# A change to a kernel

A Trainium2 kernel in raw Bass. Each change is traced through the code before it is run; then its result is given, and at the end why.

## The inputs

From the reference program:

~~~python
kernel_name = 'mk_cond_seq_d4_seqx_r4_7df1fe'
~~~

The reference program's inputs, by name, type and shape:

~~~text
x: float32 [4, 512, 512]
itok_B_17_1546: int32 [4]
itok_B_1_2: int32 [4]
_lenS: int32 [4]
L0_cond_Wq: float32 [512, 512]
L0_cond_Wk: float32 [512, 512]
L0_cond_Wv: float32 [512, 512]
L0_cond_Wp: float32 [512, 512]
L0_cond_bp: float32 [512]
L0_cond_cW1: float32 [512, 2048]
L0_cond_cb1: float32 [2048]
L0_cond_cW2: float32 [2048, 512]
L0_cond_cb2: float32 [512]
L0_cond_mW1: float32 [1024, 2048]
L0_cond_mb1: float32 [2048]
L0_cond_mW2: float32 [2048, 512]
L0_cond_mb2: float32 [512]
L1_cond_W_down: float32 [3, 512, 256]
L1_cond_b_down: float32 [3, 256]
L1_cond_W_up: float32 [3, 256, 512]
L1_cond_b_up: float32 [3, 512]
L1_cond_gamma: float32 [3, 512]
L1_cond_beta: float32 [3, 512]
L2_cond_Wq: float32 [512, 512]
L2_cond_Wk: float32 [512, 512]
L2_cond_Wv: float32 [512, 512]
L2_cond_Wp: float32 [512, 512]
L2_cond_bp: float32 [512]
L2_cond_cW1: float32 [512, 2048]
L2_cond_cb1: float32 [2048]
L2_cond_cW2: float32 [2048, 512]
L2_cond_cb2: float32 [512]
L2_cond_mW1: float32 [1024, 2048]
L2_cond_mb1: float32 [2048]
L2_cond_mW2: float32 [2048, 512]
L2_cond_mb2: float32 [512]
L3_cond_W_down: float32 [3, 512, 256]
L3_cond_b_down: float32 [3, 256]
L3_cond_W_up: float32 [3, 256, 512]
L3_cond_b_up: float32 [3, 512]
L3_cond_ln_w: float32 [3, 512]
L3_cond_ln_b: float32 [3, 512]
~~~

## The kernel

This version passes the check below. Parts that the changes do not touch are left out, as marked.

~~~python
from contextlib import ExitStack
import numpy as np
import concourse.bass as bass
from concourse import mybir
F32, F32R, I32 = mybir.dt.float32, mybir.dt.float32r, mybir.dt.int32
ACT, ALU, AX = mybir.ActivationFunctionType, mybir.AluOpType, mybir.AxisListType
P = 128
D = 512
T = 512
KT = D // P
HID = 2048
HC = 256
MC = HC // P
CH = HID // HC
BATCHES, GROUP, LAYERS, ROLES = 4, 2, 2, 3
ROUNDS = LAYERS * BATCHES // GROUP
EPS = 1e-5
SCALE = float(D) ** -0.5
PIECE = 1024
BLK = 256
STAGE_BLOCKS = 7
A11, A12, S1, S2, A22, S3, S4 = range(7)
UP_AT = {A11: 0, A12: 1, S1: 2, S2: 3, S3: 4, A22: 5, S4: 6}
DOWN_AT = {A11: 0, S1: 1, S2: 2, A12: 3, S3: 4, A22: 5, S4: 6}
PARTS = {"A": ((0, 4), (4, 3)), "C": ((0, 4), (4, 3)), "D": ((0, 3), (3, 4))}
PAIR_PARTS = ((0, 2, 1), (6, 1, 1), (3, 2, 2), (2, 2, 2))
PAIR_RING_GROUP = (4, 11, 14, 4)
BP, CB1, CB2, MB1, MB2 = 0, KT, KT + HID // P, 2 * KT + HID // P, 2 * KT + 2 * HID // P
NVEC = 3 * KT + 2 * HID // P
BD, BU, GA, BE = 0, MC, MC + KT, MC + 2 * KT
NAVEC = MC + 3 * KT
FOLDS = 2 * LAYERS
N_FOLD = 4 * FOLDS
SLOTS = 2 * CH
LASTS = (CH - 1, SLOTS - 1)
PAIRS = CH // 2 - 1
M_Y0, M_V0, M_S0, M_Y1, M_V1, M_T0, M_S1 = range(0, 28, KT)
M_O0, M_T1, M_O1 = (28, 29, 34, 35), 30, (36, 37, 38, 39)
M_ATT = 40
S_Y0, S_V0, S_Y1, S_V1, S_P0, S_P1 = range(0, 24, KT)
S_ATT = 24
Q1, Q5, Q6, Q2, Q7, Q4, Q3 = range(7)
PRODUCTS = 7
WEIGHT = {Q1: A11, Q2: A12, Q5: S1, Q6: S2, Q4: A22, Q7: S3, Q3: S4}
BANK = {Q1: 0, Q6: 0, Q7: 0, Q4: 0, Q5: 1, Q2: 2, Q3: 3}
FRESH = (Q1, Q5)
COPY_P1, COPY_P5, COPY_U2 = range(3)
C22, C12 = range(2)
UP_ORDER = ((Q5, Q1, Q6, Q2, Q7, Q4, Q3), (Q1, Q5, Q6, Q2, Q7, Q4, Q3), (Q1, Q5, Q6, Q2, Q3, Q7, Q4), (Q5, Q1, Q6, Q2, Q3, Q7, Q4))
def up_order(n):
    return 0 if n == CH - 1 else 1 if n == SLOTS - 1 else 3 if 1 < n < CH else 2
DOWN_ORDER = ((Q1, Q5, Q6, Q3, Q7, Q4, Q2), (Q1, Q5, Q6, Q3, Q7, Q2, Q4))
PAIR_ORDER = (Q1, Q5, Q3, Q6, Q7, Q4, Q2)
DRAIN = {Q1: (0, 0), Q2: (0, 0), Q5: (1, 2), Q6: (1, 0), Q3: (1, 0), Q7: (1, 2), Q4: (0, 2)}
LAST_DRAIN = {(0, 0): Q2, (0, 2): Q4, (1, 0): Q3, (1, 2): Q7}
FIRST_DRAIN = (Q1, Q5, Q6, Q4)
PAIR_LAST_DRAIN = {(0, 0): Q2, (0, 2): Q4, (1, 0): Q6, (1, 2): Q7}
PAIR_FIRST_DRAIN = (Q1, Q5, Q3, Q4)
RING_GROUP = {("A", 0): 0, ("C", 0): 4, ("A", 1): 8, ("C", 1): 11, ("D", 0): 11, ("D", 1): 14}
RING_D = 14
RING = 18
def ring_of(part):
    at = {}
    for q, block in WEIGHT.items():
        pos = (DOWN_AT if part == "D" else UP_AT)[block]
        for group, (first, n) in enumerate(PARTS[part]):
            if first <= pos < first + n:
                at[q] = RING_GROUP[part, group] + pos - first
    return at
PAIR_GROUP, RING_E = {}, {}
for pair_q, pair_block in WEIGHT.items():
    for pair_g, (pair_first, pair_n, pair_step) in enumerate(PAIR_PARTS):
        pair_pos = range(pair_first, pair_first + pair_n * pair_step, pair_step)
        if DOWN_AT[pair_block] in pair_pos:
            PAIR_GROUP[pair_q] = pair_g
            RING_E[pair_q] = PAIR_RING_GROUP[pair_g] + 2 * pair_pos.index(DOWN_AT[pair_block])
RING_A, RING_C, RING_DQ = ring_of("A"), ring_of("C"), ring_of("D")
B11, B21, T1, B22, T2, T3, T4 = range(7)
HI_AT = {B11: 0, B21: 2, T1: 4, B22: 6, T2: 16, T3: 20, T4: 24}
LO_AT = {B11: 8, B21: 10, T1: 12, B22: 14, T2: 18, T3: 22, T4: 26}
OPERAND = {Q1: B11, Q5: T1, Q6: T2, Q2: B21, Q7: T3, Q4: T4, Q3: B22}
XTILES = 28
BUILT = {B11: 1, B21: 2, T1: 3, B22: 4, T2: 5, T3: 6, T4: 7}
BUILDS = 7
HID_AT = {B11: 0, B21: 1, T2: 2, B22: 3, T1: 4, T4: 4, T3: 5}
HID_RAW = {B11: 0, B21: 1, B22: 3, T1: 0, T3: 2, T2: 3, T4: 1}
HID_TILES = 6
HID_SPLIT = (B11, T1, B22, T3, B21, T2, T4)
HID_SUMS = (T1, T3, T2, T4)
PAIR_PH = {B11: 0, T1: 2, B22: 4}
PAIR_VC = {T2: (0, 2), T3: (4, 6), B21: (8, 10), T4: (12, 14)}
RAW_ODD_AT = 16
PAIR_SPLIT = ((B11, 0), (B11, 1), (T1, 0), (T1, 1), (B22, 0), (B21, 0), (B22, 1), (T3, 0), (B21, 1), (T2, 0), (T3, 1), (T2, 1),
              (T4, 0), (T4, 1))
PAIR_SUMS = ((T1, 0), (T1, 1), (T3, 0), (T2, 0), (T3, 1), (T2, 1), (T4, 0), (T4, 1))
CMS_T = {T1: 2, T2: 3, T3: 4, T4: 5}
B12 = 7
ATT_BUILT = {B11: 1, B21: 2, B12: 4, T1: 5, B22: 7, T2: 8, T3: 9, T4: 10}
ATT_BUILDS = 10
ATT_T = {T1: 1, T3: 2, T2: 3, T4: 4}
T_STEPS = 5
PLAIN_PRODUCTS = 6
PLAIN_DONE = (1, 2, 5, 6)
BANK8 = {Q1: 0, Q5: 1, Q2: 2, Q6: 3, Q7: 4, Q4: 5, Q3: 6}
ORDER8 = ((Q1, Q5, Q2, Q6, Q7, Q4, Q3), (Q1, Q2, Q5, Q3, Q6, Q7, Q4))
C11_8, U2_8, U2P5_8, C12_8, U3_8, C22_8, C21_8 = range(1, 8)
def paired(n):
    return n < 2 * PAIRS
def seven(n):
    return CH <= n < SLOTS - 1
def amid(n):
    return 0 < n < CH - 1 or CH < n < SLOTS - 1
def counts(per_slot):
    before, total = [], 0
    for n in range(SLOTS):
        before.append(total)
        total += per_slot(n)
    return before, total
PROD_BEFORE, ROUND_PRODUCTS = counts(lambda n: PLAIN_PRODUCTS if n == 0 else 2 * PRODUCTS if n == CH else PRODUCTS)
SNAP_BEFORE, ROUND_SNAPS = counts(lambda n: 0 if n == 0 else 1 if n == CH else 3)
COMB_BEFORE, ROUND_COMBS = counts(lambda n: 0 if n == 0 else 7 if n == CH else 2)
DOWN_BEFORE, ROUND_DOWNS = counts(
    lambda n: PRODUCTS * (n % 2 == 0) if paired(n) else PRODUCTS if seven(n) else GROUP * KT)
HID_BEFORE, ROUND_HIDDEN = counts(lambda n: 2 * PRODUCTS * (n % 2 == 0) if paired(n) else PRODUCTS if seven(n) else 4)
PAIR_HSUMS = PAIRS * len(PAIR_SUMS)
ROUND_HSUMS = PAIR_HSUMS + len(HID_SUMS) * (SLOTS - 1 - CH)
SPLIT = ((0, 2, 3, 1), (0, 3, 1, 2))
def split_order(n):
    return SPLIT[n in LASTS]
def weight_stream():
    ops, pieces = [], []
    def plain(r, name, at):
        pieces.append(((r, name), at))
        ops.append((r, name))
    def staged_up(r, n):
        pieces.append(((r, "A", n), 0))
        if n >= CH:
            pieces.append(((r, "C", n), 1))
    def up(r, n, group):
        if group == 0:
            staged_up(r, n)
        for part in "A" if n < CH else "AC":
            ops.append((r, part, n, group))
    def down(r, n):
        pieces.append(((r, "D", n), 2))
        ops.append((r, "D", n))
    def pair_first(r, n):
        pieces.append(((r, "E", n), 1))
        ops.append((r, "E", n, 0))
    def seven_down(r, n, group):
        if group == 0:
            pieces.append(((r, "D", n), 2))
        ops.append((r, "D", n, group))
    def adapter_down(r):
        plain(r, "d0", 0)
        plain(r, "d1", 1)
    for r in range(ROUNDS):
        if r == 0:
            for name, at in (("A0", 1), ("A1", 2), ("U0", 0), ("U1", 1)):
                plain(r, name, at)
        plain(r, "P", 0)
        up(r, 1, 0)
        ops.append((r, "A", 1, 1))
        for n in range(1, CH - 1):
            if n % 2 == 0:
                ops.append((r, "E", n - 1, 3))
            if n > 1:
                ops.append((r, "A", n, 1))
            if n % 2:
                pair_first(r, n)
                ops.append((r, "E", n, 1))
            up(r, n + 1, 0)
            if n % 2:
                ops.append((r, "E", n, 2))
        ops.append((r, "A", CH - 1, 1))
        down(r, CH - 2)
        staged_up(r, CH)
        ops.append((r, "A", CH, 0))
        down(r, CH - 1)
        ops += [(r, "C", CH, 0), (r, "A", CH, 1), (r, "C", CH, 1)]
        up(r, CH + 1, 0)
        for n in range(CH + 1, SLOTS):
            seven_down(r, n - 1, 0)
            ops.append((r, "A", n, 1))
            seven_down(r, n - 1, 1)
            ops.append((r, "C", n, 1))
            if n + 1 < SLOTS:
                up(r, n + 1, 0)
        adapter_down(r)
        down(r, SLOTS - 1)
        plain(r, "u0", 2)
        plain(r, "u1", 0)
        if r + 1 < ROUNDS:
            for name, at in (("A0", 1), ("A1", 2), ("U0", 0), ("U1", 1)):
                plain(r + 1, name, at)
    return ops, pieces
OPS, PIECES = weight_stream()
W_AT = {key: N_FOLD + n + 1 for n, key in enumerate(OPS)}
STAGE_OF = dict(PIECES)
LAST_OP = {}
for op_key in OPS:
    LAST_OP[op_key[:3]] = W_AT[op_key]
STAGE_NTH, STAGE_FREE = {}, {}
stage_held, stage_loads = [[], [], []], [0, 0, 0]
for piece_key, stage_at in PIECES:
    both = (stage_at, stage_at + 1) if piece_key[1] == "E" else (stage_at,)
    stage_loads[stage_at] += 1
    STAGE_NTH[piece_key] = stage_loads[stage_at]
    STAGE_FREE[piece_key] = max(LAST_OP[stage_held[at][-1]] if stage_held[at] else N_FOLD for at in both)
    for at in both:
        stage_held[at].append(piece_key)
PIECES_READY = []
for prep_n in range(1, SLOTS):
    PIECES_READY.append(("A", prep_n))
    if prep_n % 2 and paired(prep_n):
        PIECES_READY.append(("E", prep_n))
    if prep_n >= CH:
        PIECES_READY.append(("C", prep_n))
        if seven(prep_n - 1):
            PIECES_READY.append(("D", prep_n - 1))
PIECE_AT = {piece: n for n, piece in enumerate(p for p in PIECES_READY if p[0] != "E")}
COPIES = {"A": 7, "C": 7, "D": 4, "E": 7}
EARLY = (3, 5)
BATCHES_READY, READY_IN = {}, {}
for prep_layer in range(LAYERS):
    prep_left = list(PIECES_READY)
    for prep_n in range(-len(EARLY) if prep_layer == 0 else 0, SLOTS):
        prep_size = EARLY[prep_n] if prep_n < 0 else 2 if prep_n < CH else 3
        BATCHES_READY[prep_layer, prep_n], prep_left = prep_left[:prep_size], prep_left[prep_size:]
        for piece in BATCHES_READY[prep_layer, prep_n]:
            READY_IN[prep_layer, piece] = prep_n
def batch_count(layer, n, per_piece):
    return sum(per_piece(kind) for before in range(layer + 1) for kind, _ in BATCHES_READY.get((before, n), ()))
PLAIN_RING = {"P": 4, "A0": 0, "A1": 4, "U0": 8, "U1": 14, "d0": 0, "d1": 4, "u0": 8, "u1": 14}
def build(nc, x_t, codes, roles, fold_w, cms_w, mod_w, ada_w, vecs, avecs, out):
    folded = nc.dram_tensor("folded", (FOLDS, 2, P, PIECE), F32, kind="Internal").ap()
    ready_w = nc.dram_tensor("ready_w", (LAYERS, len(PIECE_AT), STAGE_BLOCKS, P, BLK), F32, kind="Internal").ap()
    ready_pair = nc.dram_tensor("ready_pair", (LAYERS, PAIRS, STAGE_BLOCKS, P, 2 * BLK), F32, kind="Internal").ap()
    x_mid = nc.dram_tensor("x_mid", (2, P, GROUP, KT, T), F32, kind="Internal").ap()
    ctx = ExitStack()
    with ctx:
        cursor = [1152]
        def place(name, shape, dt=F32, at=None):
            size = 4
            for n in shape[1:]:
                size *= n
            if at is None:
                at = cursor[0]
                cursor[0] = (at + size + 31) // 32 * 32
            return nc.alloc_sbuf_tensor_at(name, shape, dt, offset=at)
        def sem(name):
            return ctx.enter_context(nc.semaphore(name))
        tile_bytes = 4 * T
        xa_at = cursor[0]
        xa = place("xa", [P, XTILES, T], F32R)
        vc_at = cursor[0]
        vc = place("vc", [P, XTILES, T], F32R)
        raw_odd = place("raw_odd", [P, KT, T], F32, at=vc_at + RAW_ODD_AT * tile_bytes)
        pc = place("pc", [P, GROUP, KT, T], F32, at=vc_at + HI_AT[T3] * tile_bytes)
        ph_at = cursor[0]
        ph_hi, ph_lo = (place(f"ph_{n}", [P, HID_TILES, T], F32R) for n in ("hi", "lo"))
        lsum = place("lsum", [P, GROUP, T], F32, at=ph_at + HID_AT[T1] * tile_bytes)
        raw = place("raw", [P, KT, T])
        snap = place("snap", [P, 1, T])
        stage_at = cursor[0]
        stage = [place(f"stage{n}", [P, STAGE_BLOCKS, BLK]) for n in range(3)]
        stage_pair = place("stage_pair", [P, STAGE_BLOCKS, 2 * BLK], F32, at=stage_at + 4 * STAGE_BLOCKS * BLK)
        fold_staging = place("fold_staging", [P, 4, PIECE], F32, at=stage_at)
        xs = place("xs", [P, GROUP, KT, T])
        ring = place("ring", [P, 2, RING * BLK], F32R)
        ident = place("ident", [P, P])
        mean_w = place("mean_w", [P, P], F32R)
        mean_f = place("mean_f", [P, P])
        vec = place("vec", [P, LAYERS, NVEC])
        avec = place("avec", [P, LAYERS * BATCHES, NAVEC])
        cbias = place("cbias", [P, LAYERS * BATCHES, KT])
        code_i = place("code_i", [P, BATCHES], I32)
        code_f = place("code_f", [P, BATCHES])
        role_sb = place("role_sb", [1, BATCHES], I32)
        feat_i = place("feat_i", [P, KT], I32)
        feat_f = place("feat_f", [P, KT])
        hot = place("hot", [P, BATCHES, KT])
        eps = place("eps", [P, 1])
        smax = place("smax", [P, GROUP * KT])
        nmax = place("nmax", [P, GROUP * KT])
        rsum = place("rsum", [P, GROUP * KT])
        rinv = place("rinv", [P, GROUP * KT])
        bank = [ctx.enter_context(nc.psum_tensor(f"bank{i}", [P, 512], F32)) for i in range(4)]
        pair = [ctx.enter_context(nc.psum_tensor(f"bank{i}{i + 1}", [P, 2, 512], F32)) for i in (4, 6)]
        bank += [two[:, j, :] for two in pair for j in range(2)]
        stage_in = [sem(f"stage_in{n}") for n in range(3)]
        w_hi, w_lo = sem("w_hi"), sem("w_lo")
        copied, summed_once, prepared = ({n: sem(f"{name}{n + len(EARLY)}") for n in range(-len(EARLY), SLOTS - 1)}
                                         for name in ("copied", "summed_once", "prepared"))
        fold_in = [sem(f"fold_in{i}") for i in range(4)]
        fold_done, fold_raw = sem("fold_done"), sem("fold_raw")
        fold_out = [sem("fold_out0"), sem("fold_out1")]
        x_in, x_early, x_res, x_kept = (sem(n) for n in ("x_in", "x_early", "x_res", "x_kept"))
        small_in, role_in, avec_in = sem("small_in"), sem("role_in"), sem("avec_in")
        const_ready, iota_ready, code_ready, hot_ready, cbias_ready = (
            sem(n) for n in ("const_ready", "iota_ready", "code_ready", "hot_ready", "cbias_ready"))
        att_done, at_hi, at_lo = sem("att_done"), sem("at_hi"), sem("at_lo")
        smax_done, nmax_ready, exp_done, rinv_done, p_ready = (
            sem(n) for n in ("smax_done", "nmax_ready", "exp_done", "rinv_done", "p_ready"))
        x_hi, x_lo = sem("x_hi"), sem("x_lo")
        attn_f, attn_t, attn_hi, attn_lo = (sem(n) for n in ("attn_f", "attn_t", "attn_hi", "attn_lo"))
        cms_t, cms_hi, cms_lo = (sem(n) for n in ("cms_t", "cms_hi", "cms_lo"))
        prod_done, down_done, snapped, combined, gelu_done, h_hi, h_lo, added = (
            sem(n) for n in ("prod_done", "down_done", "snapped", "combined", "gelu_done", "h_hi", "h_lo", "added"))
        hid_sum = sem("hid_sum")
        res_added = [sem(f"res_added{b}") for b in range(GROUP)]
        z_ready, z_hi, z_lo = (sem(n) for n in ("z_ready", "z_hi", "z_lo"))
        ada_done, ada_raw, ada_hi, ada_lo, ada_added = (
            sem(n) for n in ("ada_done", "ada_raw", "ada_hi", "ada_lo", "ada_added"))
        sum_step, ls_hi_ready, ls_lo_ready, stat_done, centred, squared, std_ready, rstd_ready, scaled, x_final = (
            sem(n) for n in ("sum_step", "ls_hi_ready", "ls_lo_ready", "stat_done", "centred", "squared",
                             "std_ready", "rstd_ready", "scaled", "x_final"))
        out_done = sem("out_done")
        def f32(ap):
            return ap.bitcast(F32)
        def half_hi(t, b, k):
            return t[:, 4 * b + k, :]
        def half_lo(t, b, k):
            return t[:, 8 + 4 * b + k, :]
        def yp_hi(k):
            return xa[:, HI_AT[T3] + k, :]
        def yp_lo(k):
            return xa[:, HI_AT[T3] + KT + k, :]
        def ls_hi(b):
            return xa[:, HI_AT[T2] + b, :]
        def ls_lo(b):
            return xa[:, LO_AT[T2] + b, :]
        def block_hi(t, block, j=0, n=2):
            return t[:, HI_AT[block] + j:HI_AT[block] + j + n, :]
        def block_lo(t, block, j=0, n=2):
            return t[:, LO_AT[block] + j:LO_AT[block] + j + n, :]
        FOLD_ORDER = (0, 2, 1, 3)
        def fold_piece(f, q):
            half, k = q // 2, 2 * (q % 2)
            if f % 2 == 0:
                return [vc[:, 8 * h + 4 * half + k:8 * h + 4 * half + k + 2, :] for h in range(2)]
            if half == 0:
                return [xa[:, HI_AT[T3] + KT * h + k:HI_AT[T3] + KT * h + k + 2, :] for h in range(2)]
            return [ph_hi[:, k:k + 2, :], ph_lo[:, k:k + 2, :]]
        def fold_stage(n):
            return fold_staging[:, n, :].rearrange("p (k n) -> p k n", k=2)
        def staged(key):
            if key[1] == "E":
                first, n, step = PAIR_PARTS[key[3]]
                return stage_pair[:, first:first + (n - 1) * step + 1:step, :]
            first, n = PARTS[key[1]][key[3]] if len(key) == 4 else (0, 4)
            return stage[STAGE_OF[key[:3]]][:, first:first + n, :]
        def plain_down_ring(n):
            return PAIR_RING_GROUP[0] if n == CH - 2 else RING_D
        def ring_part(key, h):
            if key[1] == "E":
                at, n = PAIR_RING_GROUP[key[3]], PAIR_PARTS[key[3]][1]
                return ring[:, h, at * BLK:(at + 2 * n) * BLK].rearrange("p (k n) -> p k n", k=n)
            if len(key) == 4:
                at, n = RING_GROUP[key[1], key[3]], PARTS[key[1]][key[3]][1]
            else:
                at, n = plain_down_ring(key[2]) if key[1] == "D" else PLAIN_RING[key[1]], 4
            return ring[:, h, at * BLK:(at + n) * BLK].rearrange("p (k n) -> p k n", k=n)
        def ready_piece(layer, kind, n):
            if kind == "E":
                return ready_pair[layer, n // 2, :, :, :]
            return ready_w[layer, PIECE_AT[kind, n], :, :, :]
        def batch_in(r, n):
            layer = 0 if r == 0 else r // 2 + 1 if r % 2 else LAYERS
            return layer if BATCHES_READY.get((layer, n)) else None
        def plain_down_at(r, n, b, m):
            return r * ROUND_DOWNS + DOWN_BEFORE[n] + b * KT + m + 1
        def seven_down_at(r, n, q):
            return r * ROUND_DOWNS + DOWN_BEFORE[n] + DOWN_ORDER[n + 1 in LASTS].index(q) + 1
        def pair_down_at(r, i, q):
            return r * ROUND_DOWNS + DOWN_BEFORE[2 * i] + PAIR_ORDER.index(q) + 1
        def pair_split_at(r, i, blk, j):
            return r * ROUND_HIDDEN + HID_BEFORE[2 * i] + PAIR_SPLIT.index((blk, j)) + 1
        def pair_sum_at(r, i, blk, j):
            return r * ROUND_HSUMS + i * len(PAIR_SUMS) + PAIR_SUMS.index((blk, j)) + 1
        def added_at(r, n, b, m):
            if paired(n):
                return pair_down_at(r, n // 2, PAIR_LAST_DRAIN[b, m // 2 * 2])
            return seven_down_at(r, n, LAST_DRAIN[b, m // 2 * 2]) if seven(n) else plain_down_at(r, n, b, m)
        def down_at(r, n, b):
            return plain_down_at(r, n, b, KT - 1)
        def down_end(r, n):
            return r * ROUND_DOWNS + DOWN_BEFORE[n] + (PRODUCTS if seven(n) else GROUP * KT)
        def prod_at(r, n, q):
            return r * ROUND_PRODUCTS + PROD_BEFORE[n] + UP_ORDER[up_order(n)].index(q) + 1
        def plain_at(r, tile):
            return r * ROUND_PRODUCTS + PLAIN_DONE[tile]
        def prod8_at(r, part, q):
            return r * ROUND_PRODUCTS + PROD_BEFORE[CH] + PRODUCTS * part + ORDER8[part].index(q) + 1
        def snap_at_(r, n, which):
            return r * ROUND_SNAPS + SNAP_BEFORE[n] + which + 1
        def comb_at(r, n, which):
            return r * ROUND_COMBS + COMB_BEFORE[n] + (1 - which if amid(n) else which) + 1
        def comb8_at(r, which):
            return r * ROUND_COMBS + COMB_BEFORE[CH] + which
        def hidden_at(r, n, tile):
            return r * ROUND_HIDDEN + HID_BEFORE[n] + split_order(n).index(tile) + 1
        def operand_at(r, n, blk):
            return r * ROUND_HIDDEN + HID_BEFORE[n] + HID_SPLIT.index(blk) + 1
        def raw_free(r, n, tile):
            i = n // 2 - 1
            if n < CH - 1:
                return pair_split_at(r, i, *((T4, T2) if n % 2 else (T1, T3))[tile // 2:][:1], tile % 2)
            if seven(n - 1):
                return operand_at(r, n - 1, (T1, T4, T3, T2)[tile])
            return hidden_at(r, n - 1, tile)
        def raw_summed(r, n, tile):
            i = n // 2 - 1
            if n % 2:
                return pair_sum_at(r, i, T4, tile % 2)
            return pair_sum_at(r, i, T2, tile % 2) if tile < 2 else 0
        def raw_of(n):
            return raw_odd if n % 2 and paired(n) else raw
        def pair_hi(blk, j):
            return ph_hi[:, PAIR_PH[blk] + j, :] if blk in PAIR_PH else vc[:, PAIR_VC[blk][0] + j, :]
        def pair_lo(blk, j):
            return ph_lo[:, PAIR_PH[blk] + j, :] if blk in PAIR_PH else vc[:, PAIR_VC[blk][1] + j, :]
        def pair_raw(blk, j):
            return {B11: raw, T1: raw, T3: raw}.get(blk, raw_odd)[:, {B11: 0, T1: 0, T3: 2, B21: 0, T4: 0, B22: 2, T2: 2}[blk] + j, :]
        PAIR_TILE = {B11: (0, 1), B21: (0, 1), B22: (2, 3)}
        def hsum_at(r, n, blk):
            return r * ROUND_HSUMS + PAIR_HSUMS + len(HID_SUMS) * (n - CH) + HID_SUMS.index(blk) + 1
        def gelu_at(r, n, tile):
            order = (0, 1, 2, 3) if n == 0 else (0, 2, 3, 1) if amid(n) or n == CH else (0, 3, 1, 2)
            return (r * SLOTS + n) * 4 + order.index(tile) + 1
        block = ctx.enter_context(nc.Block())
        @block.sync
        def _(sp):
            def load(key, src):
                at = STAGE_OF[key]
                sp.wait_ge(w_lo, STAGE_FREE[key])
                sp.dma_start(stage[at][:, 0:4, :].rearrange("p k n -> p (k n)"), src).then_inc(stage_in[at], 16)
            def load_ready(key):
                layer, at = key[0] // 2, STAGE_OF[key]
                to = stage_pair if key[1] == "E" else stage[at]
                n = READY_IN[layer, key[1:]]
                sp.wait_ge(w_lo, STAGE_FREE[key])
                sp.wait_ge(prepared[n], 16 * batch_count(layer, n, lambda kind: 2))
                sp.dma_start(to[:, :, :], ready_piece(layer, *key[1:]).rearrange("b p n -> p b n")).then_inc(stage_in[at], 16)
            def prepare(layer, slot):
                under = ((A11, 0, 0), (A12, 0, 1), (S4, 0, 1), (S1, 1, 0), (S3, 1, 0), (S2, 1, 1), (A22, 1, 1))
                for kind, n in BATCHES_READY[layer, slot]:
                    to = ready_piece(layer, kind, n)
                    if n < CH:
                        piece = cms_w[2 * (layer * CH + n) + (kind == "E"), :, :]
                    else:
                        piece = mod_w[3 * (layer * CH + n - CH) + "ACD".index(kind), :, :]
                    if kind == "D":
                        halves = piece.rearrange("p (k m n) -> p k m n", k=2, m=2)
                        for first, last, m in ((A11, A12, 0), (S1, S2, 1), (S3, A22, 1)):
                            first, last = DOWN_AT[first], DOWN_AT[last]
                            sp.dma_start(to[first:last + 1:last - first, :, :].rearrange("b p n -> p b n"),
                                         halves[:, :, m, :]).then_inc(copied[slot], 16)
                        sp.dma_start(to[DOWN_AT[S4], :, :], halves[:, 1, 0, :]).then_inc(copied[slot], 16)
                    elif kind == "E":
                        chunks = cms_w[2 * (layer * CH + n - 1) + 1, :, :], piece
                        for block, m, k in under:
                            sp.dma_start(to[DOWN_AT[block], :, :].rearrange("p (k n) -> p k n", k=2),
                                         chunks[k].rearrange("p (k m n) -> p k m n", k=2, m=2)[:, :, m, :]).then_inc(copied[slot], 16)
                    else:
                        halves = piece.rearrange("p (k m n) -> p k m n", k=4, m=2)
                        for block, m, k in under:
                            sp.dma_start(to[UP_AT[block], :, :].rearrange("p (k n) -> p k n", k=2),
                                         halves[:, 2 * k:2 * k + 2, m, :]).then_inc(copied[slot], 16)
            def load_attend(r):
                layer = r // 2
                for w, names in enumerate((("A0", "A1"), ("U0", "U1"))):
                    sp.wait_ge(fold_out[w], layer * 16 + 16)
                    for q, name in enumerate(names):
                        load((r, name), folded[2 * layer + w, q, :, :])
            def load_up(r, n, part="A"):
                load_ready((r, part, n))
            def load_down(r, n):
                layer = r // 2
                if n < CH:
                    load((r, "D", n), cms_w[2 * (layer * CH + n) + 1, :, :])
                elif seven(n):
                    load_ready((r, "D", n))
                else:
                    load((r, "D", n), mod_w[3 * (layer * CH + n - CH) + 2, :, :])
            def load_pair(r, n):
                load_ready((r, "E", n))
            def load_ada(r, b, q):
                role = sp.value_load(role_sb[0:1, (r % 2) * GROUP + b:(r % 2) * GROUP + b + 1], min_val=0, max_val=ROLES - 1)
                src = ada_w[bass.ds(((r // 2) * ROLES + role) * 2 + q, 1), :, :].rearrange("a p n -> (a p) n")
                load((r, "du"[q] + str(b)), src)
            def keep_x(r):
                to = x_mid[r] if r < 2 else out[r - 2]
                done = x_kept if r < 2 else out_done
                for n in range(GROUP * KT):
                    sp.wait_ge(x_final, r * GROUP * KT + n + 1)
                    sp.dma_start(to[:, n // KT, n % KT, :], xs[:, n // KT, n % KT, :]).then_inc(done, 16)
            for q in range(N_FOLD):
                if q >= 4:
                    sp.wait_ge(w_lo, q - 3)
                sp.dma_start(fold_staging[:, q % 4, :], fold_w[q - q % 4 + FOLD_ORDER[q % 4]]).then_inc(fold_in[q % 4], 16)
            sp.wait_ge(role_in, 16)
            load_attend(0)
            for r in range(ROUNDS):
                load((r, "P"), cms_w[2 * (r // 2) * CH, :, :])
                if r == 0:
                    sp.wait_ge(fold_out[1], 16 * LAYERS)
                    prepare(0, -2)
                load_up(r, 1)
                load_pair(r, 1)
                if r == 0:
                    prepare(0, -1)
                if r:
                    keep_x(r - 1)
                    if r - 1 < 2:
                        sp.wait_ge(x_kept, 16 * GROUP * KT * r)
                    else:
                        sp.wait_ge(out_done, 16 * GROUP * KT)
                    sp.dma_start(xs[:, :, :, :], x_t[1] if r == 1 else x_mid[r - 2]).then_inc(x_res, 16)
                for n in range(1, SLOTS):
                    if batch_in(r, n - 1) is not None:
                        prepare(batch_in(r, n - 1), n - 1)
                    if n + 1 < SLOTS:
                        load_up(r, n + 1)
                    else:
                        load_ada(r, 0, 0)
                        load_ada(r, 1, 0)
                    if n >= CH:
                        load_down(r, n)
                    if CH <= n + 1 < SLOTS:
                        load_up(r, n + 1, "C")
                    if n < CH and not paired(n):
                        load_down(r, n)
                    elif n % 2 == 0 and paired(n):
                        load_pair(r, n + 1)
                load_ada(r, 0, 1)
                load_ada(r, 1, 1)
                if r + 1 < ROUNDS:
                    sp.wait_ge(prod_done, prod_at(r, SLOTS - 1, Q3))
                    sp.dma_start(pc[:, :, :, :], x_t[1] if r == 0 else x_mid[r - 1]).then_inc(x_early, 16)
                    load_attend(r + 1)
            keep_x(ROUNDS - 1)
            sp.wait_ge(out_done, 16 * 2 * GROUP * KT)
        @block.gpsimd
        def _(pool):
            pool.memset(ident[:, :], 0.0).then_inc(iota_ready, 1)
            pool.memset(mean_f[:, :], 1.0 / D)
            pool.memset(eps[:, :], EPS)
            pool.iota(feat_i[:, :], pattern=[[P, KT]], base=0, channel_multiplier=1).then_inc(iota_ready, 1)
            pool.wait_ge(iota_ready, 1)
            pool.affine_select(out=ident[:, :], in_=ident[:, :], compare_op=ALU.not_equal, fill=1.0,
                               base=0, pattern=[[-1, P]], channel_multiplier=1).then_inc(const_ready, 1)
            pool.dma_start(role_sb[:, :], roles).then_inc(role_in, 16)
            pool.dma_start(vec[:, :, :], vecs).then_inc(small_in, 16)
            pool.dma_start(code_i[:, :], codes.to_broadcast((P, BATCHES))).then_inc(small_in, 16)
            pool.wait_ge(role_in, 16)
            for n in range(BATCHES):
                role = pool.value_load(role_sb[0:1, n:n + 1], min_val=0, max_val=ROLES - 1)
                for layer in range(LAYERS):
                    pool.dma_start(avec[:, BATCHES * layer + n, :],
                                  avecs[bass.ds(role + ROLES * layer, 1), :, :].rearrange("a p n -> (a p) n")).then_inc(avec_in, 16)
            def rows(w, block):
                return w[block, :, :].rearrange("(g q) n -> g (q n)", q=2048 // w.shape[2])
            def sum_once(layer, slot):
                pool.wait_ge(copied[slot], 16 * batch_count(layer, slot, COPIES.get))
                for kind, n in BATCHES_READY[layer, slot]:
                    w, at = ready_piece(layer, kind, n), UP_AT if kind in ("A", "C") else DOWN_AT
                    for block, more in ((S1, A22), (S3, A11), (S4, A22)):
                        pool.dma_start(rows(w, at[block]), rows(w, at[more]), accum_op=ALU.add, max_dma_last_dim=8192).then_inc(summed_once[slot], 16)
            def sum_twice(layer, slot):
                pool.wait_ge(summed_once[slot], 16 * batch_count(layer, slot, lambda kind: 3))
                for kind, n in BATCHES_READY[layer, slot]:
                    w, at = ready_piece(layer, kind, n), UP_AT if kind in ("A", "C") else DOWN_AT
                    for block in (S2, S4):
                        pool.dma_start(rows(w, at[block]), rows(w, at[S3]), accum_op=ALU.add, max_dma_last_dim=8192).then_inc(prepared[slot], 16)
            def sum_ahead(r, n):
                for step, before in ((sum_twice, 2), (sum_once, 1)):
                    if n >= before and batch_in(r, n - before) is not None:
                        step(batch_in(r, n - before), n - before)
            def hidden_sum(r, n, blk):
                if blk == T1:
                    pool.wait_ge(gelu_done, gelu_at(r, n, 2))
                    pool.wait_ge(h_lo, operand_at(r, n, B11))
                    pool.tensor_tensor(raw[:, 0, :], raw[:, 0, :], raw[:, 2, :], ALU.subtract).then_inc(hid_sum, 1)
                elif blk == T3:
                    pool.wait_ge(gelu_done, gelu_at(r, n, 3))
                    pool.wait_ge(hid_sum, hsum_at(r, n, T1))
                    pool.tensor_tensor(raw[:, 2, :], raw[:, 3, :], raw[:, 2, :], ALU.subtract).then_inc(hid_sum, 1)
                elif blk == T2:
                    pool.wait_ge(h_lo, operand_at(r, n, B22))
                    pool.wait_ge(hid_sum, hsum_at(r, n, T3))
                    pool.tensor_tensor(raw[:, 3, :], raw[:, 0, :], raw[:, 3, :], ALU.add).then_inc(hid_sum, 1)
                else:
                    pool.wait_ge(h_lo, operand_at(r, n, B21))
                    pool.wait_ge(hid_sum, hsum_at(r, n, T2))
                    pool.tensor_tensor(raw[:, 1, :], raw[:, 3, :], raw[:, 1, :], ALU.subtract).then_inc(hid_sum, 1)
            def pair_sum(r, i, blk, j):
                c = 2 * i
                if blk == T1:
                    pool.wait_ge(gelu_done, gelu_at(r, c, 2 + j))
                    pool.wait_ge(h_lo, pair_split_at(r, i, B11, j))
                    pool.tensor_tensor(raw[:, j, :], raw[:, j, :], raw[:, 2 + j, :], ALU.subtract).then_inc(hid_sum, 1)
                elif blk == T3:
                    pool.wait_ge(gelu_done, gelu_at(r, c + 1, 2 + j))
                    pool.wait_ge(hid_sum, pair_sum_at(r, i, T1, j))
                    pool.tensor_tensor(raw[:, 2 + j, :], raw_odd[:, 2 + j, :], raw[:, 2 + j, :], ALU.subtract).then_inc(hid_sum, 1)
                elif blk == T2:
                    pool.wait_ge(h_lo, pair_split_at(r, i, B22, j))
                    pool.wait_ge(hid_sum, pair_sum_at(r, i, T3, j))
                    pool.tensor_tensor(raw_odd[:, 2 + j, :], raw[:, j, :], raw_odd[:, 2 + j, :], ALU.add).then_inc(hid_sum, 1)
                else:
                    pool.wait_ge(h_lo, pair_split_at(r, i, B21, j))
                    pool.wait_ge(hid_sum, pair_sum_at(r, i, T2, j))
                    pool.tensor_tensor(raw_odd[:, j, :], raw_odd[:, 2 + j, :], raw_odd[:, j, :], ALU.subtract).then_inc(hid_sum, 1)
            def residual(r, b):
                if b == 0:
                    if r == 0:
                        pool.wait_ge(x_in, 16)
                    else:
                        pool.wait_ge(x_res, 16 * r)
                pool.wait_ge(added, added_at(r, CH - 1, b, KT - 1))
                pool.dma_start(xs[:, b, :, :], pc[:, b, :, :], accum_op=ALU.add).then_inc(res_added[b], 16)
            for early in range(-len(EARLY), 0):
                sum_once(0, early)
                sum_twice(0, early)
            for r in range(ROUNDS):
                for n in range(1, CH):
                    i = n // 2
                    if n % 2 and paired(n):
                        pair_sum(r, i, T1, 0)
                        pair_sum(r, i, T1, 1)
                        sum_ahead(r, n)
                        for j in range(2):
                            pair_sum(r, i, T3, j)
                            pair_sum(r, i, T2, j)
                    elif n % 2 == 0:
                        pair_sum(r, i - 1, T4, 0)
                        pair_sum(r, i - 1, T4, 1)
                        sum_ahead(r, n)
                    else:
                        sum_ahead(r, n)
                residual(r, 0)
                for n in range(CH, SLOTS):
                    if n > CH:
                        hidden_sum(r, n - 1, T4)
                    else:
                        residual(r, 1)
                    sum_ahead(r, n)
                    if n < SLOTS - 1:
                        hidden_sum(r, n, T1)
                        hidden_sum(r, n, T3)
                        hidden_sum(r, n, T2)
        @block.tensor
        def _(pe):
            def tile(dst, parts, done_sem, ready=None, start=True):
                last = len(parts) - 1
                for n, (lh, ll, rh, rl) in enumerate(parts):
                    if ready:
                        ready(n)
                    pe.matmul(dst, lh, rh, start=start and n == 0, stop=False, skip_group_check=not start)
                    pe.matmul(dst, lh, rl, start=False, stop=False, skip_group_check=not start)
                    done = pe.matmul(dst, ll, rh, start=False, stop=n == last, skip_group_check=not start)
                if done_sem is not None:
                    done.then_inc(done_sem, 1)
            def plain_w(name, lo, hi):
                at = PLAIN_RING[name] * BLK
                return ring[:, 0, at + lo:at + hi], ring[:, 1, at + lo:at + hi]
            def fold(f):
                def operand(half, k):
                    hi, lo = fold_piece(f, 2 * half + k // 2)
                    return hi[:, k % 2, :], lo[:, k % 2, :]
                for m in range(KT):
                    if f >= 2:
                        pe.wait_ge(fold_raw, 4 * (f - 2) + m + 1)
                    parts = []
                    for k in range(KT):
                        lh, ll = operand(0, k)
                        parts.append((lh[:, m * P:(m + 1) * P], ll[:, m * P:(m + 1) * P], *operand(1, k)))
                    tile(bank[4 * (f % 2) + m][:, :], parts, fold_done,
                         (lambda k: pe.wait_ge(w_lo, 4 * f + 2 + k // 2 * 2)) if m == 0 else None)
            def project_y(b, m, dst):
                tile(dst, [(*plain_w(f"A{k // 2}", (k % 2) * D + m * P, (k % 2) * D + (m + 1) * P),
                            half_hi(xa, b, k), half_lo(xa, b, k)) for k in range(KT)], att_done)
            def project_v(b, m, dst):
                tile(dst, [(half_hi(xa, b, k)[:, m * P:(m + 1) * P], half_lo(xa, b, k)[:, m * P:(m + 1) * P],
                            *plain_w(f"U{k // 2}", (k % 2) * D, (k % 2 + 1) * D)) for k in range(KT)], att_done)
            def scores(b, m, dst):
                tile(dst, [(yp_hi(k)[:, m * P:(m + 1) * P], yp_lo(k)[:, m * P:(m + 1) * P],
                            half_hi(xa, b, k), half_lo(xa, b, k)) for k in range(KT)], att_done)
            def transposed(b, j, dst):
                for i in range(KT):
                    done = pe.transpose(dst[:, i * P:(i + 1) * P], pc[:, b, i, j * P:(j + 1) * P], ident[:, :])
                done.then_inc(att_done, 1)
            def attended(b, m, dst, p_hi, p_lo, ready=None):
                tile(dst, [(half_hi(vc, b, k)[:, m * P:(m + 1) * P], half_lo(vc, b, k)[:, m * P:(m + 1) * P],
                            p_hi(k), p_lo(k)) for k in range(KT)], att_done, ready)
            def stat(dst, b):
                pe.matmul(dst, mean_w[:, :], ls_hi(b), start=True, stop=False)
                pe.matmul(dst, mean_w[:, :], ls_lo(b), start=False, stop=True).then_inc(stat_done, 1)
            def norm_stat(r, what, banks):
                for b in range(GROUP):
                    pe.wait_ge(ls_lo_ready, r * 4 + (2 * what + b + 1))
                    stat(bank[banks[b]][:, :], b)
            V0_BANKS = (6, 7, 4, 5)
            def attend(r):
                before = r - 1
                s0, e0 = r * S_ATT, r * GROUP * KT
                pe.wait_ge(w_lo, W_AT[r, "A1"])
                pe.wait_ge(x_lo, 4 * r + 2)
                for m in range(KT):
                    if r == 0:
                        pe.wait_ge(fold_raw, 8 + m + 1)
                    else:
                        pe.wait_ge(ada_added, before * GROUP * KT + KT + m + 1)
                    project_y(0, m, bank[m][:, :])
                if r:
                    norm_stat(before, 0, (4, 5))
                pe.wait_ge(w_lo, W_AT[r, "U1"])
                for m in range(KT):
                    if r == 0:
                        pe.wait_ge(fold_raw, 12 + KT)
                    elif m >= 2:
                        pe.wait_ge(centred, before * GROUP * KT + (m - 1) * KT)
                    project_v(0, m, bank[V0_BANKS[m]][:, :])
                pe.wait_ge(at_lo, s0 + S_Y0 + KT)
                for m in range(KT):
                    scores(0, m, bank[m][:, :])
                if r:
                    pe.wait_ge(at_lo, s0 + S_V0 + 2)
                    norm_stat(before, 1, (6, 7))
                pe.wait_ge(x_lo, 4 * r + 4)
                pe.wait_ge(at_lo, s0 + S_V0 + KT)
                for m in range(KT):
                    if r and m >= 2:
                        pe.wait_ge(std_ready, before * GROUP + (m - 1))
                    project_y(1, m, bank[4 + m][:, :])
                for m in range(KT):
                    pe.wait_ge(exp_done, e0 + m + 1)
                    project_v(1, m, bank[m][:, :])
                pe.wait_ge(p_ready, e0 + KT)
                for m in range(KT):
                    pe.wait_ge(at_lo, s0 + S_Y1 + m + 1)
# ... lines 743 to 758 left out
            def operand(src, blocks, q):
                return [(ring[:, 0, blocks[q] * BLK + j * P:blocks[q] * BLK + (j + 1) * P],
                         ring[:, 1, blocks[q] * BLK + j * P:blocks[q] * BLK + (j + 1) * P],
                         src[:, HI_AT[OPERAND[q]] + j, :], src[:, LO_AT[OPERAND[q]] + j, :]) for j in range(2)]
# ... lines 763 to 766 left out
                def operand_ready(k):
                    if n == 1 and k == 0:
                        pe.wait_ge(attn_lo, r * ATT_BUILDS + ATT_BUILT[OPERAND[q]])
                    if n > CH and k == 2 and q in (Q1, Q7 if n in LASTS else Q3):
                        pe.wait_ge(w_lo, W_AT[r, "C", n, int(q != Q1)])
                tile(bank[BANK[q]][:, :], parts, prod_done, operand_ready, start=q in FRESH)
            def up_plain(r):
                def weights(m, k):
                    at = PLAIN_RING["P"] * BLK + (2 * k + m) * P
                    return ring[:, 0, at:at + P], ring[:, 1, at:at + P]
# ... lines 777 to 926 left out
            def seven_first(r, n):
                up(r, n, Q1)
                up(r, n, Q5)
                down_product(r, n - 1, Q1)
                up(r, n, Q6)
                down_product(r, n - 1, Q5)
                down_product(r, n - 1, Q6)
                up(r, n, Q2)
# ... lines 935 to 997 left out
            def last_amid(m):
                if m == 0:
                    last_stat(0, 0)
                else:
                    last_stat(0, 1, range(m - 1, m) if m < KT - 1 else range(m - 1, KT))
                if m == 2:
                    last_stat(1, 0)
# ... lines 1005 to 1014 left out
            def split_hi(key):
                piece = key[:3]
                act.wait_ge(stage_in[STAGE_OF[piece]], 16 * STAGE_NTH[piece])
                act.activation(ring_part(key, 0), staged(key), ACT.Copy).then_inc(w_hi, 1)
            def up_hi(r, n, group):
                for part in "A" if n < CH else "AC":
                    split_hi((r, part, n, group))
            def plain_hi(at, src, dst):
                for m in range(KT):
                    act.wait_ge(att_done, at + m + 1)
                    act.activation(dst(m), src(m), ACT.Copy).then_inc(at_hi, 1)
            def exps(r, b, banks):
                for m in range(KT):
                    at = KT * b + m
                    act.wait_ge(nmax_ready, r * GROUP * KT + at + 1)
                    act.activation(pc[:, b, m, :], banks[m][:, :], ACT.Exp, bias=nmax[:, at:at + 1], scale=SCALE,
                                   accum_out=rsum[:, at:at + 1]).then_inc(exp_done, 1)
            def x_split(r, b):
                src = xs if r == 0 else pc
                if r:
                    act.wait_ge(x_early, 16 * r)
                for k in range(0, KT, 2):
                    act.activation(xa[:, 4 * b + k:4 * b + k + 2, :], src[:, b, k:k + 2, :], ACT.Copy).then_inc(x_hi, 1)
            def operand_hi(t, blk, src, done, j=0, n=2):
                act.activation(block_hi(t, blk, j, n), src, ACT.Copy).then_inc(done, 1)
# ... lines 1040 to 1061 left out
                def attn(b, m):
                    act.wait_ge(att_done, m0 + (M_O0, M_O1)[b][m] + 1)
                    act.activation(pc[:, b, m, :], bank[4 + m][:, :], ACT.Identity,
                                   bias=vec[:, layer, BP + m:BP + m + 1]).then_inc(attn_f, 1)
# ... lines 1066 to 1088 left out
                def turn(tile):
                    act.wait_ge(prod_done, plain_at(r, tile))
                    act.activation(raw[:, tile, :], bank[tile][:, :], ACT.Gelu, bias=hidden_bias(r, 0, tile % 2)).then_inc(gelu_done, 1)
# ... lines 1092 to 1136 left out
            def take(r, n, q, to):
                act.wait_ge(prod_done, prod_at(r, n, q))
                act.activation(to, bank[BANK[q]][:, :], ACT.Copy).then_inc(snapped, 1)
            def hidden_bias(r, n, m):
                at = CB1 + MC * n + m if n < CH else MB1 + MC * (n - CH) + m
                return vec[:, r // 2, at:at + 1]
            def gelu(r, n, tile, src):
                act.activation(raw_of(n)[:, tile, :], src, ACT.Gelu, bias=hidden_bias(r, n, tile % 2),
                               scale=-1.0 if tile % 2 else 1.0).then_inc(gelu_done, 1)
            def hidden_hi(r, n, tile):
                act.wait_ge(gelu_done, gelu_at(r, n, tile))
                act.activation(ph_hi[:, tile, :], raw[:, tile, :], ACT.Copy).then_inc(h_hi, 1)
            def operand_b_hi(r, n, blk):
                act.wait_ge(gelu_done, gelu_at(r, n, HID_RAW[blk]))
                if seven(n - 1):
                    act.wait_ge(down_done, seven_down_at(r, n - 1, {B11: Q1, B21: Q2, B22: Q3}[blk]))
                act.activation(ph_hi[:, HID_AT[blk], :], raw[:, HID_RAW[blk], :], ACT.Copy).then_inc(h_hi, 1)
# ... lines 1154 to 1219 left out
            def pair_b_hi(r, i, blk, j):
                act.wait_ge(gelu_done, gelu_at(r, 2 * i + (blk != B11), PAIR_TILE[blk][j]))
                act.activation(pair_hi(blk, j), pair_raw(blk, j), ACT.Copy).then_inc(h_hi, 1)
            def pair_t_hi(r, i, blk, j):
                act.wait_ge(hid_sum, pair_sum_at(r, i, blk, j))
                act.activation(pair_hi(blk, j), pair_raw(blk, j), ACT.Copy, scale=-1.0 if blk == T2 else 1.0).then_inc(h_hi, 1)
            def raw_wait(r, n, tile):
                if n > 1:
                    act.wait_ge(h_lo, raw_free(r, n, tile))
                    if n < CH - 1 and raw_summed(r, n, tile):
                        act.wait_ge(hid_sum, raw_summed(r, n, tile))
# ... lines 1231 to 1343 left out
            def norm_sums(r, what):
                for b in range(GROUP):
                    act.wait_ge(sum_step, r * 12 + 6 * what + 3 * b + 3)
                    act.activation(ls_hi(b), lsum[:, b, :], ACT.Copy).then_inc(ls_hi_ready, 1)
# ... lines 1348 to 1355 left out
            def norm_std(r, banks, at=(3, 4), batches=range(GROUP)):
                for b in batches:
                    act.wait_ge(stat_done, r * 4 + at[b])
                    act.activation(lsum[:, b, :], bank[banks[b]][:, :], ACT.Sqrt, bias=eps[:, :]).then_inc(std_ready, 1)
            def fold_hi(f):
                if f >= 2:
                    act.wait_ge(fold_done, KT * (f - 1))
                for n, q in enumerate(FOLD_ORDER):
                    act.wait_ge(fold_in[n], 16 * (f + 1))
                    act.activation(fold_piece(f, q)[0], fold_stage(n), ACT.Copy).then_inc(w_hi, 1)
# ... lines 1366 to 1421 left out
            def split_lo(key):
                dve.wait_ge(w_hi, W_AT[key])
                dve.tensor_tensor(ring_part(key, 1), staged(key), f32(ring_part(key, 0)), ALU.subtract).then_inc(w_lo, 1)
            def up_lo(r, n, group):
                for part in "A" if n < CH else "AC":
                    split_lo((r, part, n, group))
            def plain_lo(at, src, hi, lo):
                for m in range(KT):
                    dve.wait_ge(at_hi, at + m + 1)
                    dve.tensor_tensor(lo(m), src(m), f32(hi(m)), ALU.subtract).then_inc(at_lo, 1)
            def softmax(r, b, m_at, banks):
                e0 = r * GROUP * KT
                def normalize(m):
                    at = KT * b + m
                    dve.wait_ge(exp_done, e0 + at + 1)
                    dve.reciprocal(rinv[:, at:at + 1], rsum[:, at:at + 1]).then_inc(rinv_done, 1)
                    dve.wait_ge(rinv_done, e0 + at + 1)
                    dve.tensor_scalar(pc[:, b, m, :], pc[:, b, m, :], rinv[:, at:at + 1], None, ALU.mult).then_inc(p_ready, 1)
# ... lines 1440 to 1449 left out
            def x_split(r, b):
                src = xs if r == 0 else pc
                for h, k in enumerate(range(0, KT, 2)):
                    dve.wait_ge(x_hi, 4 * r + 2 * b + h + 1)
                    dve.tensor_tensor(xa[:, 8 + 4 * b + k:8 + 4 * b + k + 2, :], src[:, b, k:k + 2, :],
                                      f32(xa[:, 4 * b + k:4 * b + k + 2, :]), ALU.subtract).then_inc(x_lo, 1)
            def operand_lo(t, blk, src, hi_sem, at, lo_sem, j=0, n=2):
                dve.wait_ge(hi_sem, at)
                dve.tensor_tensor(block_lo(t, blk, j, n), src, f32(block_hi(t, blk, j, n)), ALU.subtract).then_inc(lo_sem, 1)
            def t_one(j, f_sem, f_at, t_sem):
                dve.wait_ge(f_sem, f_at)
                dve.tensor_tensor(raw[:, j, :], pc[:, 0, j, :], pc[:, 1, j, :], ALU.subtract).then_inc(t_sem, 1)
# ... lines 1462 to 1521 left out
                def combine8(q, to, other):
                    dve.wait_ge(prod_done, prod8_at(r, 1, q))
                    dve.tensor_tensor(to, bank[BANK8[q]][:, :], other, ALU.add).then_inc(combined, 1)
# ... lines 1525 to 1562 left out
            def down_add(r, n, b, m):
                dve.wait_ge(down_done, plain_down_at(r, n, b, m))
                src = bank[4 + m][:, :]
                acc = (pc if n < CH else xs)[:, b, m, :]
                dve.wait_ge(added, added_at(r, n - 1, b, m))
                dve.tensor_tensor(acc, src, acc, ALU.add).then_inc(added, 1)
# ... lines 1569 to 1801 left out
            def norm_lo(r, what):
                for b in range(GROUP):
                    dve.wait_ge(ls_hi_ready, r * 4 + 2 * what + b + 1)
                    dve.tensor_tensor(ls_lo(b), lsum[:, b, :], f32(ls_hi(b)), ALU.subtract).then_inc(ls_lo_ready, 1)
            def norm_sums(r):
                dve.wait_ge(ada_added, (r + 1) * GROUP * KT)
                for b in range(GROUP):
                    norm_sum3(r, 0, b, lambda k: xs[:, b, k, :], None)
                norm_lo(r, 0)
            def norm_centre(r, b, at=None):
                dve.wait_ge(stat_done, r * 4 + (b + 1 if at is None else at))
                for k in range(KT):
                    dve.tensor_tensor(xs[:, b, k, :], xs[:, b, k, :], bank[4 + b][:, :], ALU.subtract).then_inc(centred, 1)
            def norm_square_sums(r):
                for b in range(GROUP):
                    norm_sum3(r, 1, b, lambda k: raw[:, k % 2, :],
                              lambda n: dve.wait_ge(squared, r * GROUP * KT + KT * b + n + 2))
                norm_lo(r, 1)
            def norm_rstd(r, b):
                dve.wait_ge(std_ready, r * GROUP + b + 1)
                dve.reciprocal(lsum[:, b, :], lsum[:, b, :]).then_inc(rstd_ready, 1)
            def norm_scale(r, b):
                dve.wait_ge(rstd_ready, r * GROUP + b + 1)
                for k in range(KT):
                    dve.tensor_tensor(xs[:, b, k, :], xs[:, b, k, :], lsum[:, b, :], ALU.mult).then_inc(scaled, 1)
            def norm_affine(r, b):
                row = 2 * r + b
                for k in range(KT):
                    dve.wait_ge(scaled, r * GROUP * KT + KT * b + k + 1)
                    dve.tensor_scalar(xs[:, b, k, :], xs[:, b, k, :], avec[:, row, GA + k:GA + k + 1],
                                      avec[:, row, BE + k:BE + k + 1], ALU.mult, ALU.add).then_inc(x_final, 1)
            def fold_lo(f):
                for n, q in enumerate(FOLD_ORDER):
                    dve.wait_ge(w_hi, 4 * f + n + 1)
                    hi, lo = fold_piece(f, q)
                    dve.tensor_tensor(lo, fold_stage(n), f32(hi), ALU.subtract).then_inc(w_lo, 1)
# ... lines 1838 to 1879 left out
def _tiles(w):
    n = w.shape[0] // P
    return w.reshape(n, P, w.shape[1]).transpose(1, 0, 2).reshape(P, n * w.shape[1])
def _pieces(a):
    return a.reshape(P, -1, PIECE).transpose(1, 0, 2)
def _vector(v):
    return v.reshape(-1, P).T
def kernel(**inputs):
# ... lines 1888 to 1917 left out
    args = [nc.dram_tensor(k, v.shape, mybir.dt.from_np(v.dtype), kind="ExternalInput").ap() for k, v in arrays.items()]
    out = nc.dram_tensor("out", (2, P, GROUP, KT, T), F32, kind="ExternalOutput").ap()
# ... lines 1920 to 1923 left out
~~~

## The check

Each version is built for the chip and then run in the instruction-level simulator with its race detector on. The run must end, and the outputs must be finite and agree with the reference within bounds. A version can fail by a data race, a semaphore race, a deadlock, NaN or inf, wrong values, a read of memory that it has not written, or a refusal by the build. The simulator fills memory that was never written with NaN and refuses most reads of bytes that still belong to an earlier tile. The race detector takes semaphore waits and drains, with what follows from them, as order. Queue order serves between TensorE's matmuls and transposes, except in the row-tile case below; on another engine it does not order a compute instruction's write after an earlier compute instruction's read, whatever the distance. It also counts as data races, when nothing orders them, two engines on one PSUM bank and 32-partition quadrant, reads included; two matmuls from different row tiles of one tiling mode into one bank and quadrant; and two Pool instructions in which different Q7 cores both read or both write the same 16 partitions, the cores being counted from each operand's start partition. A wait on an engine's compute instruction covers its earlier compute instructions. Most reads of SBUF or PSUM bytes last written under another tensor's name are refused, padding included.

## Change 1, to the kernel above

~~~diff
--- before.py
+++ after.py
@@ -225,7 +225,7 @@
 for prep_layer in range(LAYERS):
     prep_left = list(PIECES_READY)
     for prep_n in range(-len(EARLY) if prep_layer == 0 else 0, SLOTS):
-        prep_size = EARLY[prep_n] if prep_n < 0 else 2 if prep_n < CH else 3
+        prep_size = EARLY[prep_n] if prep_n < 0 else 2 if prep_n < CH else 3 + prep_layer
         BATCHES_READY[prep_layer, prep_n], prep_left = prep_left[:prep_size], prep_left[prep_size:]
         for piece in BATCHES_READY[prep_layer, prep_n]:
             READY_IN[prep_layer, piece] = prep_n
@@ -574,7 +574,7 @@
                     for block in (S2, S4):
                         pool.dma_start(rows(w, at[block]), rows(w, at[S3]), accum_op=ALU.add, max_dma_last_dim=8192).then_inc(prepared[slot], 16)
             def sum_ahead(r, n):
-                for step, before in ((sum_twice, 2), (sum_once, 1)):
+                for step, before in ((sum_twice, 3), (sum_once, 2)):
                     if n >= before and batch_in(r, n - before) is not None:
                         step(batch_in(r, n - before), n - before)
             def hidden_sum(r, n, blk):
~~~

### Trace

1. Hunks.
- Hunk 1: `prep_size` for `prep_n >= CH` becomes `3 + prep_layer`. It touches `BATCHES_READY`, `READY_IN`, `batch_count`, the thresholds on `copied`, `summed_once` and `prepared`, and the DRAM tensor `ready_w`.
- Hunk 2: in `sum_ahead`, `sum_once` runs 2 slots after its batch (was 1) and `sum_twice` 3 slots after (was 2). It touches the Pool queue position of the increments of `summed_once` and `prepared`.

2. Constants: `CH = 8`, `SLOTS = 16`, `PAIRS = 3`, `ROUNDS = 4`. `paired(n)` is n < 6; `seven(n)` is 8..14. `PIECES_READY` holds 33 pieces: A1 E1 A2 A3 E3 A4 A5 E5 A6 A7 A8 C8, then A, C, D(n-1) for n = 9..15 (A9 C9 D8 ... A15 C15 D14).

3. Batches of layer 0, which hunk 1 leaves alone: slot -2 A1 E1 A2; -1 A3 E3 A4 A5 E5; 0 A6 A7; 1 A8 C8; 2 A9 C9; 3 D8 A10; 4 C10 D9; 5 A11 C11; 6 D10 A12; 7 C12 D11; 8 A13 C13 D12; 9 A14 C14 D13; 10 A15 C15 D14. The sum is 3 + 5 + 16 + 9 = 33.

4. Batches of layer 1. Slots 0..7 take 16 pieces and 17 remain. At size 4, slots 8..11 take 16 and slot 12 takes 1 (D14); before, the last slot was 13. `batch_in` prepares layer 1 in round 1 only (round 3 gives layer 2, empty). Is every batch still summed? `sum_ahead(r, n)` runs for n = 1..15, so `sum_twice` reaches slot 12 at n = 15 and `sum_once` at n = 14. All layer-1 batches are covered. The three waits and the loops that increment all take their counts from `BATCHES_READY`, so they agree: slot 8 gives `prepared[8]` 16·2·3 = 96 after layer 0 and 96 + 128 = 224 after layer 1. Layer 1 is first read in round 2.

5. Round 0 both prepares and reads layer 0. `load_ready` blocks SP on `sp.wait_ge(prepared[n], ...)`, and `prepared[s]` for s ≥ 0 now rises only in `sum_ahead(0, s + 3)`. SP at trip n runs `prepare(0, n - 1)` and then `load_up(r, n + 1)`. Does any `sum_ahead` sit behind compute that needs a load which waits on it?

6. Trips by hand, SP against Pool.
- A6 (slot 0) loads at SP n = 5 and needs `sum_ahead(0, 3)`, which follows `pair_sum(0, 1, T1, j)`, that is `gelu_done` of slot 2. A2 comes from an early batch, so nothing blocks.
- A8 and C8 (slot 1) load at n = 7 and need `sum_ahead(0, 4)`, after T4 of pair 1 (slots 2, 3). Their weights were issued by n = 2.
- A9, C9 (slot 2) load at n = 8 and need Pool n = 5. D8 (slot 3) at n = 8 needs Pool n = 6, after T4 of pair 2, whose E5 was loaded at SP n = 4.
- A10 (slot 3) loads at n = 9. D9 and C10 (slot 4) at n = 9 need Pool n = 7; its `sum_once(0, 5)` needs `copied[5]`, issued at SP n = 6.
- A11 (slot 5) at n = 10 needs `sum_ahead(0, 8)`, after `residual(0, 0)` and `residual(0, 1)`, which wait on `added` of slot 7. D7 was loaded at n = 7. D10 (slot 6) at n = 10 needs Pool n = 9, after `hidden_sum(0, 8, T4)`: slot-8 gelu.
- D11 (slot 7) at n = 11 needs Pool n = 10, after T4 of slot 9.
- A13 (slot 8) at n = 12 needs `sum_ahead(0, 11)`, after `hidden_sum(0, 10, T4)`. That needs gelu of slot 10 and `operand_b_hi(0, 10, B21)`, which waits on `down_done` of slot 9. A10, C10 and D9 were all issued by n = 9.
- A14 (slot 9, n = 13) needs Pool n = 12; A15 (slot 10, n = 14) needs Pool n = 13, T4 of slot 12.

7. Tightest trip: can T4 of slot 10 depend on A13? SP has already issued A11, D10, C11, A12, D11 and C12 before A13. In `weight_stream`, op `(r, "A", 13, 0)` comes at the end of n = 12, after the splits of D11, A12 and C12 group 1. T4 of slot 10 is needed by the down products of slot 10, which `seven_first(r, 11)` places in slot 11. The split of A13 lies a full slot later. The same gap holds for A14 and A15, and for A12 (slot 6, Pool n = 9). No cycle shows.

8. Pool against SP. `sum_once(layer, n - 2)` at Pool n waits on `copied[n - 2]`, issued at SP trip n - 1, earlier than before in relative terms. `sum_twice` still follows its `sum_once` by one call and waits for the full `summed_once` count. The early batches are not summed through `sum_ahead`, as `n >= before` keeps slots at 0 or above.

9. Semaphores across rounds. The Trainium skill's page "DMA: Bandwidth & Descriptors" warns that two in-flight DMAs on one semaphore can fill each other's count. Layer-1 increments of `prepared[10]` come at Pool round 1, n = 13, behind `hidden_sum` waits that follow round-0 loads of A15 and D14. Round-2 loads wait for full totals. Round 2 begins with A1 (slot 0); D14 waits on `prepared[12]` ≥ 32, raised at Pool round 1, n = 15, after T4 of slot 14.

10. The ACT, DVE and PE slot bodies (`seven_slot`, `mlp`, `up_turn`) are left out; the order in step 7 rests on `OPS` and `seven_first`.

11. Weighing: batch counts agree, the last layer-1 batch (slot 12) is reached exactly at n = 15, and no wait cycle appears. The riskiest access is the load of A13..A15 in round 0, ordered by `sp.wait_ge(prepared[n], ...)` and released by `sum_ahead(0, s + 3)` one slot before the split needs it. A deadlock through the omitted lines is the residual risk. The version is expected to pass.

Verdict before the run: it passes the check (chance of passing: 85 in 100).

### Result

The version passed the check. It also gave the right result on a Trainium2 chip.

## Why change 1 passed

A near version deadlocked:

~~~text
DeadlockException: Deadlock detected!
simulate(): machine quiescent with 32 timeline(s) still parked — deadlock:
  core 0 I-10518: parked on SemWait { wait: SyncWait { sync_type: semaphore, id: 197, ant_name: Some("gelu_done"), wait_mode: sem_ge_imm, wait_value: Some(188), wait_reg: None }, receive_overhead_ns: 29 }
  core 0 I-1064: parked on SemWait { wait: SyncWait { sync_type: semaphore, id: 154, ant_name: Some("prepared15"), wait_mode: sem_ge_imm, wait_value: Some(64), wait_reg: None }, receive_overhead_ns: 0 }
[cut]
~~~

From that version to this one:

~~~diff
--- before.py
+++ after.py
@@ -226,5 +226,5 @@
     prep_left = list(PIECES_READY)
     for prep_n in range(-len(EARLY) if prep_layer == 0 else 0, SLOTS):
-        prep_size = EARLY[prep_n] if prep_n < 0 else 2 if prep_n < CH else 3
+        prep_size = EARLY[prep_n] if prep_n < 0 else 2 if prep_n < CH else 3 + prep_layer
         BATCHES_READY[prep_layer, prep_n], prep_left = prep_left[:prep_size], prep_left[prep_size:]
         for piece in BATCHES_READY[prep_layer, prep_n]:
~~~

The deciding rule comes from the code: `sum_ahead(r, n)` runs only for n = 1..15, so with `(sum_twice, 3)` a batch in slot s raises `prepared[s]` only if s ≤ 12.

Layer 0 ends at slot 10 thanks to `EARLY`. Layer 1 has 33 − 16 = 17 pieces left after slot 7. With `3 + prep_layer` it takes 4 per slot in slots 8..11 and D14 in slot 12. That batch is summed at n = 15, the last call, and `load_ready` waits for `prepared[12]` ≥ 32.

The near version keeps size 3, so slots 8..12 take 15 pieces and slot 13 holds C15 and D14. Its `sum_twice` would need n = 16 and is never issued. `prepared[13]` is named `prepared15` (`n + len(EARLY)`), and the wait is 16 · 2 pieces · 2 = 64, as I-1064 shows. The parked load is `load_down(2, 14)`: only `load_ready` waits on `prepared`, and at trip n = 14 SP issues D14 before C15. The `gelu_done` value 188 of I-10518 is (2·16 + 14)·4 + 4, the last gelu of round 2, slot 14.

Size 3 was safe in the original kernel because `(sum_twice, 2)` reached slot 13 at n = 15.

The trace in hindsight. Step 4 decided it: layer 1 ends at slot 12, and `sum_twice` reaches slot 12 at n = 15.

Step 7 is false in "The same gap holds ... for A12": A12 needs T4 of slot 8, four slots back, whereas A13 needs T4 of slot 10, three back.

Step 7 also rested on left-out lines. `seven_first` prints the down products Q1, Q5 and Q6, while T4 feeds Q4, whose place is not printed. Step 6 leaned on the omitted slot bodies too; step 10 said that they are left out, but named only step 7.

The run ended, which settles the doubt in step 11 about a wait cycle through the omitted lines; the chip run gave the right result.

To carry over. When the lag of a producer step inside a bounded loop grows, as in `sum_ahead`, check for each layer that the last batch's slot plus the lag still falls within the loop's last trip, since every `prepared` wait for a slot at 0 or above counts on those increments.
